# A change to a kernel

A Trainium2 kernel in raw Bass. Each change is traced through the code before it is run; then its result is given, and at the end why.

## The inputs

From the reference program:

~~~python
kernel_name = 'mk_xattn_ffn_d1_seqx_r4_f2c84f'
~~~

The reference program's inputs, by name, type and shape:

~~~text
x: float32 [1, 2048, 256]
ctx_768: float32 [1, 1601, 192]
L0_xattn_Wq: float32 [256, 1024]
L0_xattn_Wk: float32 [192, 1024]
L0_xattn_Wv: float32 [192, 1024]
L0_xattn_Wo: float32 [1024, 256]
L0_xattn_bo: float32 [256]
L0_ffn_router_w: float32 [8, 256]
L0_ffn_w1: float32 [8, 256, 1024]
L0_ffn_b1: float32 [8, 1024]
L0_ffn_w2: float32 [8, 1024, 256]
L0_ffn_b2: float32 [8, 256]
~~~

## The kernel

This version passes the check below. Parts that the changes do not touch are left out, as marked.

~~~python
from contextlib import ExitStack
import concourse.bass as bass
from concourse import mybir
ALU = mybir.AluOpType
ACT = mybir.ActivationFunctionType
AX = mybir.AxisListType
F32 = mybir.dt.float32
F32R = mybir.dt.float32r
BF16 = mybir.dt.bfloat16
I32 = mybir.dt.int32
U32 = mybir.dt.uint32
P = 128
EPS = 1e-5
def raw(ap):
    return ap.bitcast(F32)
class Shapes:
    def __init__(self, x, ctx, wq, router_w, w1):
        self.NT, self.D = x.shape[1], x.shape[2]
        self.NK, self.DC = ctx.shape[1], ctx.shape[2]
        self.DI = wq.shape[1]
        self.DH = 64
        self.H = self.DI // self.DH
        self.TT = self.NT // P
        self.KT = -(-self.NK // P)
        self.NKP = self.KT * P
        self.LAST = self.NK - (self.KT - 1) * P
        self.KD = self.D // P
        self.NP = self.H // 2
        self.QC = 512
# ... lines 30 to 38 stand in the diff
def refine_rstd(dve, var, rstd, tmp, done, count):
    dve.tensor_tensor(tmp, rstd, rstd, ALU.mult).then_inc(done, 1)
    dve.wait_ge(done, count + 1)
    dve.scalar_tensor_tensor(out=tmp, in0=var, scalar=EPS, in1=tmp, op0=ALU.add, op1=ALU.mult).then_inc(done, 1)
    dve.wait_ge(done, count + 2)
    dve.tensor_scalar(tmp, tmp, -0.5, 1.5, ALU.mult, ALU.add).then_inc(done, 1)
# ... lines 45 to 62 stand in the diff
            return ctx.enter_context(nc.sbuf_tensor(name, shape, dt))
        TT, KT, KD, LAST = S.TT, S.KT, S.KD, S.LAST
        HP = P // 2
        x_in = G.x_in
# ... lines 67 to 73 left out
        w_in = [sb(f"w_in{n}", [P, 2, S.DI]) for n in range(2)]
# ... lines 75 to 81 stand in the diff
        s_c, s_cz = sem("p_c_loaded"), sem("p_c_padded")
# ... lines 83 to 88 left out
        s_vev = [sem(f"p_v_copied{i}") for i in range(2)]
# ... lines 90 to 97 stand in the diff
        tjobs = ct + xt
        NTJ = len(tjobs)
        def targets(job):
            src, tiles, k = job
# ... lines 102 to 107 left out
        vjobs = [(kt, half) for kt in range(KT) for half in range(2)]
        LOADS = (48, 16, 48)
        NPJ = 4
        def width(n):
            return S.KC if n < NPJ else S.QC
# ... lines 113 to 122 stand in the diff
                sp.dma_start(c_in[:, 0:KT - 1, 0:S.DC],
                             A["ctx"][0, 0:(KT - 1) * P, :].rearrange("(t p) d -> p t d", p=P)).then_inc(s_c, 16)
                sp.dma_start(c_in[:, 0:KT - 1, S.DC:2 * P],
                             A["ctx"][0, 0:(KT - 1) * P, P:S.DC].rearrange("(t p) d -> p t d", p=P)).then_inc(s_c, 16)
                sp.wait_ge(s_cz, 1)
                sp.dma_start(c_in[0:LAST, KT - 1, 0:S.DC], A["ctx"][0, (KT - 1) * P:S.NK, :]).then_inc(s_c, 16)
                sp.dma_start(c_in[0:LAST, KT - 1, S.DC:2 * P],
                             A["ctx"][0, (KT - 1) * P:S.NK, P:S.DC]).then_inc(s_c, 16)
                def load_split(n, w):
                    sp.dma_start(w_in[n][:, 0, :], A[w][0:P, :]).then_inc(s_w[n], 16)
                    sp.dma_start(w_in[n][0:HP, 1, :], A[w][P:S.DC, :]).then_inc(s_w[n], 16)
                    sp.dma_start(w_in[n][HP:P, 1, :], A[w][P:S.DC, :]).then_inc(s_w[n], 16)
                load_split(0, "wk")
                for g in range(4):
                    t = slice(g * TT // 4, (g + 1) * TT // 4)
                    sp.dma_start(x_in[:, t, :], A["x"][0].rearrange("(t p) d -> p t d", p=P)[:, t, :]).then_inc(s_x[g], 16)
                sp.dma_start(w_in[1][:], A["wq"].rearrange("(k p) n -> p k n", p=P)).then_inc(s_w[1], 16)
                sp.wait_ge(s_wlo, 1)
                load_split(2, "wv")
                def store_weight(n, scr):
                    sp.wait_ge(s_whi, n + 1)
                    sp.wait_ge(s_wlo, n + 1)
                    for k in range(2):
# ... lines 146 to 172 stand in the diff
            @block.gpsimd
            def _(pool):
# ... lines 175 to 181 left out
                pool.affine_select(out=G.pad_bias[:], in_=G.pad_bias[:], compare_op=ALU.is_gt, fill=-10000.0,
# ... lines 183 to 194 stand in the diff
                    pool.tensor_tensor(w_lo[n], w_in[n][:], raw(w_hi[n]), ALU.subtract).then_inc(s_wlo, 1)
            @block.vector
            def _(dve):
                dve.memset(c_in[HP:P, KT - 1, :], 0.0).then_inc(s_cz, 1)
# ... lines 199 to 202 left out
                def lo(j):
# ... lines 204 to 227 left out
                for t in range(TT):
                    dve.tensor_scalar(x_in[:, t, :], x_in[:, t, :], mv[:, t, 0:1], rstd[:, t:t + 1],
                                      ALU.subtract, ALU.mult).then_inc(s_xn, 1)
                for j in range(len(ct), NTJ):
                    for n in proj_before(j):
                        proj_lo(n)
                    lo(j)
                weight_hi(2)
                for n in range(NPJ, 2 * NPJ):
# ... lines 237 to 244 stand in the diff
                    if kt >= VS:
                        dve.wait_ge(s_vst[kt % VS], 16 * (kt // VS))
                    dve.tensor_copy(v_slot[kt % VS][:, 512:1024], ps[4 + (2 * kt + 1) % 4][:]).then_inc(s_vev[1], 1)
                    rough(2 * kt + 1)
            @block.scalar
            def _(act):
                def hi(j):
                    hi_t, lo_t, r0, n = targets(tjobs[j])
                    act.wait_ge(s_ps, j + 1)
# ... lines 254 to 261 stand in the diff
                act.wait_ge(s_mv, TT)
# ... lines 263 to 276 left out
            def _(pe):
# ... lines 278 to 281 left out
                def proj(n):
                    if n >= NPJ:
                        pe.wait_ge(s_stlo, n - NPJ + 1)
                    if n < NPJ:
                        hi, lo, cols = w_hi[0], w_lo[0], slice(n * S.KC, (n + 1) * S.KC)
                        terms = [(hi[:, 0, 0:P], G.c1_hi[:, cols]), (hi[:, 0, 0:P], G.c1_lo[:, cols]), (lo[:, 0, 0:P], G.c1_hi[:, cols]),
                                 (hi[:, 1, 0:P], G.c2[:, cols]), (lo[:, 1, 0:P], G.c2[:, cols])]
                    else:
                        hi, lo, cols = w_hi[1], w_lo[1], slice((n - NPJ) * S.QC, (n - NPJ + 1) * S.QC)
# ... lines 291 to 317 left out
                for j, (kt, half) in enumerate(vjobs):
                    if j < 4:
                        pe.wait_ge(s_stlo, NPJ + j + 1)
                    else:
                        pe.wait_ge(s_vev[half], kt - 1)
                    keys = slice(kt * P, (kt + 1) * P)
                    cols = slice(half * 512, half * 512 + 512)
                    product(ps[4 + j % 4][:], [(c[:, keys], w[:, k, cols]) for c, w, k in (
# ... lines 326 to 346 stand in the diff
        eng.wait_ge(s, count)
# ... lines 348 to 369 stand in the diff
        den_c, rec_c = G.den_c, G.rec_c
        mx = sb("mx", [P, NMU])
# ... lines 372 to 390 stand in the diff
        scores_ready, exp_done, pv_done = sem("scores_ready"), sem("exp_done"), sem("pv_done")
        rough_ready, rough_used = G.rough_ready, G.rough_used
        max_ready, maxt_ready, mrow_ready = (sem(n) for n in ("max_ready", "maxt_ready", "mrow_ready"))
        proj_ready, stage_hi, stage_lo = sem("proj_ready"), sem("stage_hi"), sem("stage_lo")
        summed_dve, summed_pool = sem("summed_dve"), sem("summed_pool")
# ... lines 396 to 409 stand in the diff
                pe.wait_ge(mrow_ready, unit + 1)
            elif s in PROJ_SLOTS and s != PROJ_SLOTS[0]:
                pe.wait_ge(stage_lo, PROJ_JOBS * p + u * len(PROJ_SLOTS) + PROJ_SLOTS.index(s))
            elif s == MROW_SLOT and u < 2 and not last:
# ... lines 414 to 429 stand in the diff
            pe.wait_ge(max_ready, unit + 1)
# ... lines 431 to 441 stand in the diff
            is_q, c = block_of(n)
            if n == 0:
                pe.wait_ge(w_loaded, 32 * pair)
            if is_q:
                cols = slice(c * QC, (c + 1) * QC)
                terms = [(wq_s[:, 2 * part + k, :], xt[:, k, cols])
                         for part, xt in ((0, G.xt_hi), (0, G.xt_lo), (1, G.xt_hi)) for k in range(S.KD)]
            else:
                cols = slice(c * KC, (c + 1) * KC)
                terms = [(wk_s[:, 0, :], G.c1_hi[:, cols]), (wk_s[:, 0, :], G.c1_lo[:, cols]),
                         (wk_s[:, 2, :], G.c1_hi[:, cols]), (wk_s[:, 1, :], G.c2[:, cols]), (wk_s[:, 3, :], G.c2[:, cols])]
# ... lines 453 to 494 stand in the diff
            pool.wait_ge(summed_pool, (unit + 1) * NPL)
# ... lines 496 to 502 left out
        def act_o(act, unit):
            act.wait_ge(pv_done, (unit + 1) * KT)
# ... lines 505 to 510 left out
        def sp_den(sp, unit):
            sp.wait_ge(den_copied, unit + 1)
            for b in range(2):
                sp.dma_start(den_c[8 * b:8 * b + 8, :], den_sb[b * HP:b * HP + 1, :]).then_inc(den_moved, 16)
# ... lines 515 to 517 left out
        def sp_rec(sp, unit):
# ... lines 519 to 521 left out
            for b in range(2):
                sp.dma_start(rec[b * HP:(b + 1) * HP, :], G.rec_scr[b:b + 1, :].to_broadcast([HP, QC])).then_inc(rec_placed, 16)
# ... lines 524 to 537 stand in the diff
            t = tiles[k + 1]
            eng.wait_ge(exp_done, slot + t + 1)
            if k == 0:
                if dve:
                    wait_for(eng, joined, unit)
                else:
                    wait_for(eng, den_ready, unit - 1)
                other = probs[:, (u * KT + tiles[0]) % RING, :]
            else:
# ... lines 547 to 582 stand in the diff
                if s in PROJ_SLOTS and u < 2 and not last:
                    x_wait(pe, p, u, s, last)
                    pe_proj(pe, u * len(PROJ_SLOTS) + PROJ_SLOTS.index(s), p + 1)
# ... lines 586 to 597 stand in the diff
                    by_dve, n = tile_summed((g - RING) % KT)
                    then = p * UNITS + (g - RING) // KT
                    if by_dve:
# ... lines 601 to 607 stand in the diff
                    act_o(act, unit - 1)
                if s == DEN_SLOT and not (first and u == 0):
# ... lines 610 to 643 stand in the diff
            for u in range(UNITS):
                if not (first and u == 0):
                    pool_join(pool, (u - 1) % UNITS, p * UNITS + u - 1)
                for k in range(NPL):
# ... lines 648 to 684 stand in the diff
        G.last_dve_rec = lambda dve: dve_rec(dve, NP * UNITS - 1)
        G.last_sp_rec = lambda sp: sp_rec(sp, NP * UNITS - 1)
# ... lines 687 to 738 stand in the diff
                pool_pair(pool, 0, first=True)
                with pool.Fori(1, NP) as p:
                    pool_pair(pool, p)
                pool_join(pool, UNITS - 1, NP * UNITS - 1)
def phase_output(nc, S, A, G, sem, out):
    TT, D, E, NP, QC = S.TT, S.D, S.E, S.NP, S.QC
# ... lines 745 to 747 left out
    with ExitStack() as ctx:
        def sb(name, shape, dt=F32):
            return ctx.enter_context(nc.sbuf_tensor(name, shape, dt))
        wo_hi, wo_lo = G.wo_hi, G.wo_lo
# ... lines 752 to 783 left out
        with nc.Block() as block:
# ... lines 785 to 814 left out
            def _(pool):
# ... lines 816 to 819 left out
                def lo(b):
# ... lines 821 to 832 left out
            def _(act):
                def hi(b):
# ... lines 835 to 861 left out
            def _(dve):
                def lo(b):
# ... lines 864 to 954 left out
RT = 104
SEARCH_BITS = 30
def phase_experts(nc, S, A, G, sem, out):
    TT, D, E, HT, KD, CAP = S.TT, S.D, S.E, S.HT, S.KD, S.CAP
    ST = -(-CAP // RT)
    TAIL = CAP - (ST - 1) * RT
# ... lines 961 to 965 left out
    rows = [RT] * (ST - 1) + [TAIL]
    with ExitStack() as ctx:
        def sb(name, shape, dt=F32):
            return ctx.enter_context(nc.sbuf_tensor(name, shape, dt))
        def ps(name, shape):
# ... lines 971 to 975 left out
        part = sb("part", [P, 3], BF16)
# ... lines 977 to 979 left out
        before = sb("before", [P, P], BF16)
# ... lines 981 to 984 left out
        tile_no, slot = sb("tile_no", [P, E, TT]), sb("slot", [P, E, TT], BF16)
# ... lines 986 to 1088 left out
        def pe_xgt(pe, e, i, b, n):
# ... lines 1090 to 1096 left out
            bank, tiles = groups[n]
# ... lines 1098 to 1101 left out
        def act_xgt(act, e, n):
            act.wait_ge(xgt_ready, TJ * e + n + 1)
            src, hi, _ = xgt_views(n)
            act.activation(hi, src, ACT.Copy).then_inc(xgt_hi_done, 1)
        def dve_xgt(dve, e, n):
            dve.wait_ge(xgt_hi_done, TJ * e + n + 1)
            src, hi, lo = xgt_views(n)
# ... lines 1109 to 1133 left out
        def pe_y(pe, e, b, j):
# ... lines 1135 to 1138 left out
            bank = (ST * b + j) % 2
# ... lines 1140 to 1368 left out
def build(nc, A, out, debug=None):
    S = Shapes(A["x"], A["ctx"], A["wq"], A["router_w"], A["w1"])
    G = Shared()
    with ExitStack() as top:
        def sem(name):
# ... lines 1374 to 1381 stand in the diff
        G.table = nc.dram_tensor("table", [S.NT, S.D + S.E], F32).ap()
        G.ident = top.enter_context(nc.sbuf_tensor("ident", [P, P], F32))
        G.ones = top.enter_context(nc.sbuf_tensor("ones", [P, P], F32))
        G.pad_bias = top.enter_context(nc.sbuf_tensor("pad_bias", [P, 1], F32))
        G.scores = top.enter_context(nc.sbuf_tensor("scores", [P, S.E, S.TT], F32))
        G.b1_t = top.enter_context(nc.sbuf_tensor("b1_t", [P, S.E * S.HT], F32))
# ... lines 1388 to 1399 stand in the diff
                def sb(name, shape, dt=F32R):
# ... lines 1401 to 1411 stand in the diff
            if debug is None:
                phase_output(nc, S, A, G, sem, out)
        if debug is None:
            phase_experts(nc, S, A, G, sem, out)
# ... lines 1416 to 1418 left out
def kernel(**inputs):
# ... lines 1420 to 1423 left out
    arrays, A = {}, {}
    for name, short in _INS.items():
        a = _np.ascontiguousarray(inputs[name])
        arrays[f"in_{short}"] = a
        A[short] = nc.dram_tensor(f"in_{short}", a.shape, mybir.dt.from_np(a.dtype), kind="ExternalInput").ap()
# ... lines 1429 to 1432 left out
~~~

## The check

Each version is built for the chip and then run in the instruction-level simulator with its race detector on. The run must end, and the outputs must be finite and agree with the reference within bounds. A version can fail by a data race, a semaphore race, a deadlock, NaN or inf, wrong values, a read of memory that it has not written, or a refusal by the build. The simulator fills memory that was never written with NaN and refuses most reads of bytes that still belong to an earlier tile.

## Change 1, to the kernel above

~~~diff
--- before.py
+++ after.py
@@ -30,9 +30,12 @@
         self.QB = self.NT // self.QC
         self.UQ = 2 * self.QC
         self.KC = self.NKP // 4
-        self.MC = 402
-        self.MS = [0, self.MC - 2, self.NK - 2 * self.MC + 2, self.NK - self.MC]
-        assert self.MS[2] <= self.MS[1] + self.MC and self.DC == P + P // 2
+        self.MC = 512
+        self.MF = self.NK // self.MC
+        self.MT = self.NK - self.MF * self.MC
+        self.MT += self.MT % 2
+        self.QT = self.QC // P
+        assert self.QT * self.MT <= self.MC and self.DC == P + P // 2
         self.E, self.HID = router_w.shape[0], w1.shape[2]
         self.HT = self.HID // P
         self.CAP = int(self.NT * 2.0 / self.E) + 1
@@ -45,18 +48,27 @@
     dve.wait_ge(done, count + 3)
     dve.tensor_tensor(rstd, rstd, tmp, ALU.mult).then_inc(done, 1)
     dve.wait_ge(done, count + 4)
-def head_parts(S, G, hd):
-    HP = P // 2
-    q1, q2, k1, k2 = G.q1[hd], G.q2[hd], G.k1[hd], G.k2[hd]
-    return ((q1[0:HP, :], G.q_scr, 0), (q1[HP:P, :], G.q_scr, 0), (q2[0:HP, :], G.q_scr, 1),
-            (k1[0:HP, :], G.k_scr, 0), (k1[HP:P, :], G.k_scr, 1), (k2[0:HP, :], G.k_scr, 0))
-MJOBS = 32
+def rows_of(hd):
+    return slice(hd * (P // 2), (hd + 1) * (P // 2))
+MJOBS = 13
 ROUGH_LEAD = 2
-def rough_scores(S, G, pe, bank, hd, half, j):
-    q0, k0 = half * S.UQ + (j // 4) * P, S.MS[j % 4]
-    pe.matmul(bank[:, 0:S.MC], G.q1[hd][:, q0:q0 + P], G.k1[hd][:, k0:k0 + S.MC], start=True, stop=True).then_inc(G.rough_ready, 1)
-def rough_max(S, G, dve, bank, j):
-    dve.tensor_reduce(G.mx_part[:, j // 4, j % 4:j % 4 + 1], bank[:, 0:S.MC], AX.X, ALU.max).then_inc(G.rough_used, 1)
+def rough_scores(S, G, pe, bank, b, hd, c, j):
+    rows, q0 = rows_of(hd), c * S.QC
+    if j < MJOBS - 1:
+        t, k0 = q0 + (j // S.MF) * P, (j % S.MF) * S.MC
+        last = pe.matmul(bank[:, 0:S.MC], G.q_hi[b][rows, t:t + P], G.k_hi[b][rows, k0:k0 + S.MC], start=True, stop=True)
+    else:
+        for i in range(S.QT):
+            last = pe.matmul(bank[:, i * S.MT:(i + 1) * S.MT], G.q_hi[b][rows, q0 + i * P:q0 + (i + 1) * P],
+                             G.k_hi[b][rows, S.NK - S.MT:S.NK], start=True, stop=True)
+    last.then_inc(G.rough_ready[hd], 1)
+def rough_max(S, G, dve, bank, hd, j):
+    part = G.mx_part[:, hd * S.QT:(hd + 1) * S.QT, :]
+    if j < MJOBS - 1:
+        dve.tensor_reduce(part[:, j // S.MF, j % S.MF:j % S.MF + 1], bank[:, 0:S.MC], AX.X, ALU.max).then_inc(G.rough_used[hd], 1)
+    else:
+        dve.tensor_reduce(part[:, :, S.MF], bank[:, 0:S.QT * S.MT].rearrange("p (t k) -> p t k", k=S.MT), AX.X,
+                          ALU.max).then_inc(G.rough_used[hd], 1)
 def phase_prologue(nc, S, A, G, sem):
     with ExitStack() as ctx:
         def sb(name, shape, dt=F32):
@@ -75,7 +87,6 @@
         w_in.append(w_in[0])
         w_hi = [sb(f"w_hi{n}", [P, 2, S.DI], F32R)[:] for n in range(2)] + [G.wo_hi[:].rearrange("p (k a) n -> p k (a n)", k=2)]
         w_lo = [sb(f"w_lo{n}", [P, 2, S.DI], F32R)[:] for n in range(2)] + [G.wo_lo[:].rearrange("p (k a) n -> p k (a n)", k=2)]
-        v_st = G.v_st
         ps = [ctx.enter_context(nc.psum_tensor(f"pro_ps{i}", [P, 512], F32)) for i in range(8)]
         VS = KT * 2 * P // S.DI
         v_slot = [c_in[:].rearrange("p t c -> p (t c)")[:, i * S.DI:(i + 1) * S.DI] for i in range(VS)]
@@ -90,8 +101,7 @@
         s_vst = [sem(f"p_v_stored{i}") for i in range(VS)]
         s_id, s_ones = sem("p_ident"), sem("p_ones")
         s_rows = sem("p_rows")
-        s_proj, s_sthi, s_stlo, s_head = sem("p_proj_ready"), sem("p_stage_hi"), sem("p_stage_lo"), sem("p_head_loaded")
-        s_sst = [sem(f"p_stage_stored{i}") for i in range(2)]
+        s_proj, s_sthi, s_stlo = sem("p_proj_ready"), sem("p_stage_hi"), sem("p_stage_lo")
         ident = G.ident
         xt = [("x", range(4 * g, 4 * g + 4), k) for g in range(TT // 4) for k in range(KD)]
         ct = [("c", range(4 * g, min(4 * g + 4, KT)), k) for g in range(-(-KT // 4)) for k in range(2)]
@@ -113,10 +123,12 @@
         def proj_before(j):
             return {len(ct): (0, 1), len(ct) + 4: (2, 3)}.get(j, ())
         def rough_after(j):
-            first = len(vjobs) - MJOBS // 2 - ROUGH_LEAD
-            return [2 * (j - first) + i for i in range(2)] if first <= j < first + MJOBS // 2 else []
+            first = len(vjobs) - MJOBS - ROUGH_LEAD
+            return [j - first] if first <= j < first + MJOBS else []
         def stage(n, part):
-            return v_st[:, part, (n % 2) * S.QC:(n % 2) * S.QC + width(n)].bitcast(F32R)
+            if n < NPJ:
+                return (G.k_hi, G.k_lo)[part][0][:, n * S.KC:(n + 1) * S.KC]
+            return (G.q_hi, G.q_lo)[part][0][:, (n - NPJ) * S.QC:(n - NPJ + 1) * S.QC]
         with nc.Block() as block:
             @block.sync
             def _(sp):
@@ -146,27 +158,15 @@
                         for part, w in ((0, w_hi[n]), (1, w_lo[n])):
                             sp.dma_start(scr[:, :, part, k, :].rearrange("h p c -> p h c"),
                                          raw(w[:, k, :]).rearrange("p (h c) -> p h c", c=P)).then_inc(s_wst, 16)
-                def store_blocks(blocks, scr, w):
-                    for c, n in enumerate(blocks):
-                        sp.wait_ge(s_stlo, n + 1)
-                        for part in range(2):
-                            sp.dma_start(scr[0, part, :, c * w:(c + 1) * w], raw(stage(n, part))).then_inc(s_sst[n % 2], 16)
                 def store_v(kt):
                     sp.wait_ge(s_vev[0], kt + 1)
                     sp.wait_ge(s_vev[1], kt + 1)
                     sp.dma_start(G.v_scr[:, kt, :], v_slot[kt % VS]).then_inc(s_vst[kt % VS], 16)
                 store_weight(0, G.wk_scr)
-                store_blocks(range(NPJ), G.k_scr, S.KC)
-                store_blocks(range(NPJ, 2 * NPJ), G.q_scr, S.QC)
-                for b in range(2):
-                    sp.wait_ge(s_sst[b], 32 * NPJ)
-                for dst, scr, part in head_parts(S, G, 0):
-                    sp.dma_start(raw(dst), scr[0, part, 0:HP, :]).then_inc(s_head, 16)
                 for kt in range(KT):
                     store_v(kt)
                     if kt == KT // 2:
                         store_weight(1, G.wq_scr)
-                sp.wait_ge(s_head, 96)
                 sp.wait_ge(s_wst, 128)
                 for i in range(VS):
                     sp.wait_ge(s_vst[i], 16 * len(range(i, KT, VS)))
@@ -183,12 +183,12 @@
                                    base=LAST, pattern=[[0, 1]], channel_multiplier=-1).then_inc(s_ones, 1)
                 pool.wait_ge(s_id, 2)
                 pool.wait_ge(s_ones, 3)
-                n = 0
-                for b in range(2):
-                    for rows, value in ((G.k2[b][HP:P, :], 0.0), (G.q2[b][HP:P, :], 0.0), (G.k2[b][HP:HP + 1, 0:S.NK], 1.0)):
-                        pool.memset(raw(rows), value).then_inc(s_rows, 1)
-                        n += 1
-                        pool.wait_ge(s_rows, n)
+                pool.memset(raw(G.m_rows[:]), 0.0).then_inc(s_rows, 1)
+                pool.memset(raw(G.ones_row[:]), 0.0).then_inc(s_rows, 1)
+                pool.wait_ge(s_rows, 2)
+                for hd in range(2):
+                    pool.memset(raw(G.ones_row[hd * HP:hd * HP + 1, :]), 1.0).then_inc(s_rows, 1)
+                    pool.wait_ge(s_rows, 3 + hd)
                 for n in range(3):
                     pool.wait_ge(s_w[n], LOADS[n])
                     pool.wait_ge(s_whi, n + 1)
@@ -237,8 +237,9 @@
                     proj_lo(n)
                 def rough(job):
                     for j in rough_after(job):
-                        dve.wait_ge(G.rough_ready, j + 1)
-                        rough_max(S, G, dve, ps[j % 2], j)
+                        for hd in range(2):
+                            dve.wait_ge(G.rough_ready[hd], j + 1)
+                            rough_max(S, G, dve, ps[hd], hd, j)
                 for kt in range(KT):
                     rough(2 * kt)
                     dve.wait_ge(s_v, 2 * kt + 2)
@@ -254,8 +255,6 @@
                     act.activation(hi_t, ps[j % 4][:, 0:n], ACT.Copy).then_inc(s_hi, 1)
                 def proj_hi(n):
                     act.wait_ge(s_proj, n + 1)
-                    if n >= 2:
-                        act.wait_ge(s_sst[n % 2], 32 * (n // 2))
                     act.activation(stage(n, 0), ps[4 + n % 4][:, 0:width(n)], ACT.Copy).then_inc(s_sthi, 1)
                 for j in range(len(ct)):
                     hi(j)
@@ -326,21 +325,21 @@
                         (G.c1_hi, w_hi[2], 0), (G.c1_lo, w_hi[2], 0), (G.c1_hi, w_lo[2], 0), (G.c2, w_hi[2], 1),
                         (G.c2, w_lo[2], 1))]).then_inc(s_v, 1)
                     for r in rough_after(j):
-                        if r == 0:
-                            pe.wait_ge(s_head, 96)
-                        if r >= 2:
-                            pe.wait_ge(G.rough_used, r - 1)
-                        rough_scores(S, G, pe, ps[r % 2], 0, 0, r)
+                        for hd in range(2):
+                            if r == 0:
+                                pe.wait_ge(s_stlo, 2 * NPJ)
+                            else:
+                                pe.wait_ge(G.rough_used[hd], r)
+                            rough_scores(S, G, pe, ps[hd], 0, hd, 0, r)
 UNITS = 4
 LAG = 2
 RING = 4
-DVE_TILES = (2, 5, 9, 12)
-POOL_TILES = (0, 1, 3, 4, 6, 7, 8, 10, 11)
+DVE_TILES = (2, 3, 7, 12)
+POOL_TILES = (0, 1, 4, 5, 6, 8, 9, 10, 11)
 PROJ_SLOTS = (4, 6, 8, 10)
 DEN_SLOT, MROW_SLOT = 3, 11
 REC_SLOT, NORM_SLOT = 7, 12
 MAHEAD = 3
-PLACES = 3
 PROJ_JOBS = 2 * len(PROJ_SLOTS)
 def wait_for(eng, s, count):
     if not (isinstance(count, int) and count <= 0):
@@ -348,22 +347,25 @@
 def tile_summed(t):
     tiles = DVE_TILES if t in DVE_TILES else POOL_TILES
     return t in DVE_TILES, max(tiles.index(t), 1)
+def rough_job(u, s, last):
+    ahead = 1 if s < MJOBS - MAHEAD else 2
+    if last and u + ahead >= UNITS:
+        return None
+    return (s + MAHEAD) % MJOBS, ahead
 def phase_attention(nc, S, A, G, sem):
-    KT, DH, NP, UQ, QC, KC, MC = S.KT, S.DH, S.NP, S.UQ, S.QC, S.KC, S.MC
+    KT, DH, NP, UQ, QC, KC = S.KT, S.DH, S.NP, S.UQ, S.QC, S.KC
     HP = P // 2
     SLOTS = UNITS * KT
     SCALE = float(DH) ** -0.5
-    NMU = UQ // P
+    NMU = 2 * S.QT
     ND, NPL = len(DVE_TILES) - 1, len(POOL_TILES) - 1
-    assert SLOTS % RING == 0
+    assert SLOTS % RING == 0 and KT == MJOBS and UNITS == S.QB
     with ExitStack() as ctx:
         def sb(name, shape, dt=F32):
             return ctx.enter_context(nc.sbuf_tensor(name, shape, dt))
         wq_s = sb("wq_s", [P, 4, P], F32R)
         wk_s = sb("wk_s", [P, 4, P], F32R)
-        st_hi = sb("st_hi", [P, 2, QC], F32R)
-        st_lo = sb("st_lo", [P, 2, QC], F32R)
-        probs = sb("probs", [P, RING, UQ])
+        probs = G.x_in[:].rearrange("p t d -> p (t d)").rearrange("p (r q) -> p r q", r=RING)
         acc_d = sb("acc_d", [P, UQ])
         acc_p = sb("acc_p", [P, 2, UQ])
         den_sb = G.den_sb
@@ -372,19 +374,19 @@
         m_row = sb("m_row", [NMU, P], F32R)
         o_n = G.v_st[:, 0, :].rearrange("p (a q) -> p a q", a=2)
         o_sb, rec = G.v_st[:, 1, 0:QC], G.v_st[:, 1, QC:2 * QC]
-        vh = [sb(f"vh{b}", [P, KT, DH]) for b in range(2)]
-        G.k1.append(sb("k1_1", [P, S.NKP], F32R))
-        G.q1.append(sb("q1_1", [P, S.NT], F32R))
-        k1, q1 = G.k1, G.q1
-        k2, q2 = G.k2, G.q2
+        v0 = sb("v0", [P, NP * S.D])
+        v = [v0[:, 0:KT * P].rearrange("p (t d) -> p t d", d=P), sb("v1", [P, KT, P])[:]]
+        wo_in = v0[:].rearrange("p (h d) -> p h d", d=S.D)
+        G.k_hi.append(sb("k_hi1", [P, S.NKP], F32R)[:])
+        G.k_lo.append(sb("k_lo1", [P, S.NKP], F32R)[:])
+        G.q_hi.append(sb("q_hi1", [P, S.NT], F32R)[:])
+        G.q_lo.append(sb("q_lo1", [P, S.NT], F32R)[:])
+        k_hi, k_lo, q_hi, q_lo = G.k_hi, G.k_lo, G.q_hi, G.q_lo
         ps_s = ctx.enter_context(nc.psum_tensor("ps_s", [P, 2, 2 * QC], F32))
         ps_m = ctx.enter_context(nc.psum_tensor("ps_m", [P, 2, QC], F32))
         ps_o = ctx.enter_context(nc.psum_tensor("ps_o", [P, QC], F32))
         ps_x = ctx.enter_context(nc.psum_tensor("ps_x", [P, QC], F32))
-        w_loaded = sem("w_loaded")
-        qk_loaded = [sem(f"qk_loaded{b}") for b in range(2)]
-        v_loaded = [sem(f"v_loaded{b}") for b in range(2)]
-        stage_stored = [sem(f"stage_stored{b}") for b in range(2)]
+        w_loaded, v_loaded = sem("w_loaded"), [sem(f"v_loaded{b}") for b in range(2)]
         mrow_placed = sem("mrow_placed")
         o_stored = [sem(f"o_stored{b}") for b in range(2)]
         den_moved, rec_stored, rec_placed = sem("den_moved"), sem("rec_stored"), sem("rec_placed")
@@ -396,14 +398,6 @@
         joined = sem("joined")
         wo_loaded, wo_hi_done, wo_split = sem("wo_loaded"), sem("wo_hi_done"), sem("wo_split")
         den_ready, den_copied, rec_ready, o_copied, o_ready = sem("den_ready"), sem("den_copied"), sem("rec_ready"), sem("o_copied"), sem("o_ready")
-        def rough_places():
-            return [(j, j * KT * PLACES // MJOBS) for j in range(MJOBS)]
-        def rough_jobs(u, s, last):
-            ahead = 1 if s < KT - MAHEAD else 2
-            place = (s + MAHEAD) % KT
-            if last and u + ahead >= UNITS:
-                return []
-            return [(j, ahead, at % PLACES) for j, at in rough_places() if at // PLACES == place]
         def x_wait(pe, p, u, s, last):
             unit = UNITS * p + u
             if s == DEN_SLOT:
@@ -414,16 +408,19 @@
                 pe.wait_ge(stage_lo, PROJ_JOBS * p + (u + 1) * len(PROJ_SLOTS))
             else:
                 wait_for(pe, den_copied, unit)
-        def pe_rough(pe, hd, half, j, count):
-            wait_for(pe, rough_used, count - 1)
-            rough_scores(S, G, pe, ps_m[:, j % 2, :], hd, half, j)
+        def pe_rough(pe, b, c, j, count):
+            for hd in range(2):
+                wait_for(pe, rough_used[hd], count)
+                rough_scores(S, G, pe, ps_m[:, hd, :], b, hd, c, j)
         def dve_rough(dve, j, unit, count):
             if j == 0:
                 wait_for(dve, max_ready, unit)
-            dve.wait_ge(rough_ready, count + 1)
-            rough_max(S, G, dve, ps_m[:, j % 2, :], j)
+            for hd in range(2):
+                dve.wait_ge(rough_ready[hd], count + 1)
+                rough_max(S, G, dve, ps_m[:, hd, :], hd, j)
         def dve_max(dve, unit):
-            dve.wait_ge(rough_used, (unit + 1) * MJOBS)
+            for hd in range(2):
+                dve.wait_ge(rough_used[hd], (unit + 1) * MJOBS)
             wait_for(dve, maxt_ready, unit)
             dve.tensor_reduce(mx[:], G.mx_part[:], AX.X, ALU.max).then_inc(max_ready, 1)
         def pe_maxt(pe, unit):
@@ -431,11 +428,13 @@
             pe.transpose(ps_x[0:NMU, 0:P], mx[:], G.ident[:]).then_inc(maxt_ready, 1)
         def act_mrow(act, unit):
             act.wait_ge(maxt_ready, unit + 1)
-            wait_for(act, mrow_placed, 16 * unit)
+            wait_for(act, mrow_placed, 32 * unit)
             act.activation(m_row[:], ps_x[0:NMU, 0:P], ACT.Copy, scale=-1.0).then_inc(mrow_ready, 1)
-        def sp_mrow(sp, unit, hd, half):
+        def sp_mrow(sp, unit, u):
             sp.wait_ge(mrow_ready, unit + 1)
-            sp.dma_start(raw(q2[hd][HP:HP + 1, half * UQ:(half + 1) * UQ]), raw(m_row[:])).then_inc(mrow_placed, 16)
+            for hd in range(2):
+                sp.dma_start(raw(G.m_rows[hd * HP:hd * HP + 1, u % 2, :]),
+                             raw(m_row[hd * S.QT:(hd + 1) * S.QT, :])).then_inc(mrow_placed, 16)
         def block_of(n):
             return n % 2 == 0, n // 2
         def pe_proj(pe, n, pair):
@@ -453,42 +452,45 @@
             for i, (w, m) in enumerate(terms):
                 last = pe.matmul(ps_x[:, 0:QC if is_q else KC], w, m, start=(i == 0), stop=(i == len(terms) - 1))
             last.then_inc(proj_ready, 1)
-        def act_proj(act, n, count):
-            w = QC if block_of(n)[0] else KC
+        def stage(n, b):
+            is_q, c = block_of(n)
+            w = QC if is_q else KC
+            return w, [x[b][:, c * w:(c + 1) * w] for x in ((q_hi, q_lo) if is_q else (k_hi, k_lo))]
+        def act_proj(act, n, b, count):
+            w, (hi, lo) = stage(n, b)
             act.wait_ge(proj_ready, count + 1)
-            wait_for(act, stage_stored[n % 2], 16 * (count - n % 2))
-            act.activation(st_hi[:, n % 2, 0:w], ps_x[:, 0:w], ACT.Copy).then_inc(stage_hi, 1)
-        def dve_proj(dve, n, count):
-            w = QC if block_of(n)[0] else KC
+            act.activation(hi, ps_x[:, 0:w], ACT.Copy).then_inc(stage_hi, 1)
+        def dve_proj(dve, n, b, count):
+            w, (hi, lo) = stage(n, b)
             dve.wait_ge(stage_hi, count + 1)
-            dve.tensor_tensor(st_lo[:, n % 2, 0:w], ps_x[:, 0:w], raw(st_hi[:, n % 2, 0:w]), ALU.subtract).then_inc(stage_lo, 1)
-        def sp_proj(sp, n, pair, count):
-            is_q, c = block_of(n)
-            sp.wait_ge(stage_lo, count + 1)
-            scr, w = (G.q_scr, QC) if is_q else (G.k_scr, KC)
-            for part, st in ((0, st_hi), (1, st_lo)):
-                sp.dma_start(scr[pair, part, :, c * w:(c + 1) * w], raw(st[:, n % 2, 0:w])).then_inc(stage_stored[n % 2], 16)
+            dve.tensor_tensor(lo, ps_x[:, 0:w], raw(hi), ALU.subtract).then_inc(stage_lo, 1)
         def sp_load_w(sp, pair):
             sp.dma_start(raw(wq_s[:]), G.wq_scr[pair].rearrange("p a k c -> p (a k) c")).then_inc(w_loaded, 16)
             sp.dma_start(raw(wk_s[:]), G.wk_scr[pair].rearrange("p a k c -> p (a k) c")).then_inc(w_loaded, 16)
-        def sp_load_head(sp, pair, hd):
-            sp.dma_start(vh[hd][:], G.v_scr.rearrange("p t (h d) -> h p t d", d=DH)[2 * pair + hd]).then_inc(v_loaded[hd], 16)
-            rows = slice(hd * HP, (hd + 1) * HP)
-            if not (isinstance(pair, int) and pair == 0 and hd == 0):
-                for n, (dst, scr, part) in enumerate(head_parts(S, G, hd)):
-                    if hd == 0 and n % 3 == 0:
-                        sp.wait_ge(stage_stored[n // 3], 16 * PROJ_JOBS * pair)
-                    sp.dma_start(raw(dst), scr[pair, part, rows, :]).then_inc(qk_loaded[hd], 16)
-        def pe_pv(pe, g, slot, unit, pair):
-            hd, s = g // (2 * KT), g % KT
+        def sp_load_v(sp, pair, b):
+            sp.dma_start(v[b], G.v_scr.rearrange("p t (h d) -> h p t d", d=P)[pair]).then_inc(v_loaded[b], 16)
+        def pe_scores(pe, g, u, s, b, unit):
+            keys, qs = slice(s * P, (s + 1) * P), slice(u * QC, (u + 1) * QC)
+            for n, (k, q) in enumerate(((k_hi, q_hi), (k_lo, q_hi), (k_hi, q_lo))):
+                for hd in range(2):
+                    r = rows_of(hd)
+                    pe.matmul(ps_s[:, g % 2, hd * QC:(hd + 1) * QC], k[b][r, keys], q[b][r, qs], start=(n == 0), stop=False)
+            if s == 0:
+                pe.wait_ge(mrow_placed, 32 * (unit + 1))
+            for hd in range(2):
+                r = rows_of(hd)
+                pe.matmul(ps_s[:, g % 2, hd * QC:(hd + 1) * QC], G.ones_row[r, :], G.m_rows[r, u % 2, :],
+                          start=False, stop=True).then_inc(scores_ready, 1)
+        def pe_pv(pe, g, slot, unit, pair, b):
+            s = g % KT
             pe.wait_ge(exp_done, slot + 1)
             if s == 0:
-                if g % (2 * KT) == 0:
-                    pe.wait_ge(v_loaded[hd], 16 * (pair + 1))
+                if g == 0:
+                    pe.wait_ge(v_loaded[b], 8 * (pair + 2 - b))
                 wait_for(pe, o_copied, unit)
-            for b in range(2):
-                last = pe.matmul(ps_o[b * HP:b * HP + DH, :], vh[hd][:, s, :], probs[:, g % RING, b * QC:(b + 1) * QC],
-                                 start=(s == 0), stop=(s == KT - 1))
+            for hd in range(2):
+                last = pe.matmul(ps_o[hd * HP:hd * HP + DH, :], v[b][:, s, hd * DH:(hd + 1) * DH],
+                                 probs[:, g % RING, hd * QC:(hd + 1) * QC], start=(s == 0), stop=(s == KT - 1))
             last.then_inc(pv_done, 1)
         def pool_join(pool, u, unit):
             pool.wait_ge(summed_dve, (unit + 1) * ND)
@@ -524,14 +526,11 @@
         def dve_norm(dve, unit, u):
             dve.wait_ge(rec_placed, 32 * (unit + 1))
             dve.wait_ge(o_copied, unit + 1)
-            wait_for(dve, o_stored[u % 2], 16 * (unit - u % 2))
+            wait_for(dve, o_stored[u % 2], 8 * (unit - u % 2))
             dve.tensor_tensor(o_n[:, u % 2, :], o_sb, rec, ALU.mult).then_inc(o_ready, 1)
         def sp_store_o(sp, unit, pair, u):
-            hd, q0 = u // 2, (u % 2) * UQ
             sp.wait_ge(o_ready, unit + 1)
-            for b in range(2):
-                sp.dma_start(G.o_scr[pair, hd * HP:(hd + 1) * HP, q0 + b * QC:q0 + (b + 1) * QC],
-                             o_n[b * HP:(b + 1) * HP, u % 2, :]).then_inc(o_stored[u % 2], 16)
+            sp.dma_start(G.o_scr[pair, :, u * QC:(u + 1) * QC], o_n[:, u % 2, :]).then_inc(o_stored[u % 2], 16)
         def add_tile(eng, k, u, unit, slot, dve=False):
             tiles, done = (DVE_TILES, summed_dve) if dve else (POOL_TILES, summed_pool)
             acc = acc_d[:] if dve else acc_p[:, u % 2, :]
@@ -547,36 +546,23 @@
                 eng.wait_ge(done, unit * (len(tiles) - 1) + k)
                 other = acc
             eng.tensor_tensor(acc, other, probs[:, (u * KT + t) % RING, :], ALU.add).then_inc(done, 1)
-        def pe_pair(pe, p, first=False, last=False):
+        def pe_pair(pe, p, b, first=False, last=False):
             for g in range(SLOTS):
                 u, s = divmod(g, KT)
-                hd, half = divmod(u, 2)
                 unit, slot = p * UNITS + u, p * SLOTS + g
-                jobs = rough_jobs(u, s, last)
-                def rough(place):
-                    for j, ahead, at in jobs:
-                        if at != place:
-                            continue
-                        nu = (u + ahead) % UNITS
-                        if j == 0 and nu % 2 == 0:
-                            pe.wait_ge(qk_loaded[nu // 2], 96 * (p + (u + ahead) // UNITS + (nu // 2)))
-                        pe_rough(pe, *divmod(nu, 2), j, (unit + ahead) * MJOBS + j)
-                rough(0)
-                if s == 0:
-                    pe.wait_ge(mrow_placed, 16 * (unit + 1))
+                job = rough_job(u, s, last)
                 if not (first and g < 2):
                     pe.wait_ge(exp_done, slot - 1)
-                keys = slice(s * P, (s + 1) * P)
-                for b in range(2):
-                    qs = slice(half * UQ + b * QC, half * UQ + (b + 1) * QC)
-                    out = ps_s[:, g % 2, b * QC:(b + 1) * QC]
-                    pe.matmul(out, k1[hd][:, keys], q1[hd][:, qs], start=True, stop=False)
-                    mm = pe.matmul(out, k2[hd][:, keys], q2[hd][:, qs], start=False, stop=True)
-                    if b:
-                        mm.then_inc(scores_ready, 1)
-                    rough(b + 1)
+                pe_scores(pe, g, u, s, b, unit)
+                if job:
+                    j, ahead = job
+                    other = u + ahead >= UNITS
+                    if j == 0 and u + ahead == UNITS:
+                        pe.wait_ge(stage_lo, PROJ_JOBS * (p + 1))
+                    pe_rough(pe, 1 - b if other else b, (u + ahead) % UNITS, j, (unit + ahead) * MJOBS + j)
                 if not (first and g < LAG):
-                    pe_pv(pe, (g - LAG) % SLOTS, slot - LAG, p * UNITS + (g - LAG) // KT, p if g >= LAG else p - 1)
+                    pe_pv(pe, (g - LAG) % SLOTS, slot - LAG, p * UNITS + (g - LAG) // KT, p if g >= LAG else p - 1,
+                          b if g >= LAG else 1 - b)
                 if s == DEN_SLOT and not (first and u == 0):
                     x_wait(pe, p, u, s, last)
                     pe_den(pe, (u - 1) % UNITS, unit - 1)
@@ -586,12 +572,12 @@
                 if s == MROW_SLOT and not (last and u == UNITS - 1):
                     x_wait(pe, p, u, s, last)
                     pe_maxt(pe, unit + 1)
-        def act_pair(act, p, first=False, last=False):
+        def act_pair(act, p, b, first=False, last=False):
             for g in range(SLOTS):
                 u, s = divmod(g, KT)
                 if last and u == 1 and s == 1:
                     act.wait_ge(wo_loaded, 16)
-                    act.activation(G.wo_hi[:], G.wo_in, ACT.Copy).then_inc(wo_hi_done, 1)
+                    act.activation(G.wo_hi[:], wo_in, ACT.Copy).then_inc(wo_hi_done, 1)
                 unit, slot = p * UNITS + u, p * SLOTS + g
                 if not (first and g < RING):
                     act.wait_ge(pv_done, slot - RING + 1)
@@ -601,7 +587,7 @@
                         act.wait_ge(summed_dve, then * ND + n)
                     else:
                         act.wait_ge(summed_pool, then * NPL + n)
-                act.wait_ge(scores_ready, slot + 1)
+                act.wait_ge(scores_ready, 2 * slot + 2)
                 act.activation(probs[:, g % RING, :], ps_s[:, g % 2, :], ACT.Exp,
                                bias=G.pad_bias[:, 0:1] if s == KT - 1 else 0.0, scale=SCALE).then_inc(exp_done, 1)
                 if s == LAG - 1 and not (first and u == 0):
@@ -610,34 +596,31 @@
                     act_den(act, unit - 1)
                 if s in PROJ_SLOTS and u < 2 and not last:
                     n = u * len(PROJ_SLOTS) + PROJ_SLOTS.index(s)
-                    act_proj(act, n, PROJ_JOBS * p + n)
+                    act_proj(act, n, 1 - b, PROJ_JOBS * p + n)
                 if s == MROW_SLOT and not (last and u == UNITS - 1):
                     act_mrow(act, unit + 1)
-        def dve_pair(dve, p, first=False, last=False):
+        def dve_pair(dve, p, b, first=False, last=False):
             for g in range(SLOTS):
                 u, s = divmod(g, KT)
                 unit, slot = p * UNITS + u, p * SLOTS + g
-                jobs = rough_jobs(u, s, last)
+                job = rough_job(u, s, last)
                 if s == KT - MAHEAD and not (last and u == UNITS - 1):
                     dve_max(dve, unit + 1)
-                def rough(*places):
-                    for j, ahead, at in jobs:
-                        if at in places:
-                            dve_rough(dve, j, unit + ahead, (unit + ahead) * MJOBS + j)
-                rough(0)
                 if s == 0 and not (first and u == 0):
                     add_tile(dve, ND - 1, (u - 1) % UNITS, unit - 1, slot - KT, dve=True)
                 if s - 1 in DVE_TILES[1:]:
                     add_tile(dve, DVE_TILES.index(s - 1) - 1, u, unit, slot - s, dve=True)
                 if s - 1 in PROJ_SLOTS and u < 2 and not last:
                     n = u * len(PROJ_SLOTS) + PROJ_SLOTS.index(s - 1)
-                    dve_proj(dve, n, PROJ_JOBS * p + n)
-                rough(1, 2)
+                    dve_proj(dve, n, 1 - b, PROJ_JOBS * p + n)
+                if job:
+                    j, ahead = job
+                    dve_rough(dve, j, unit + ahead, (unit + ahead) * MJOBS + j)
                 if s == REC_SLOT and not (first and u == 0):
                     dve_rec(dve, unit - 1)
                 if last and u == 1 and s == 2:
                     dve.wait_ge(wo_hi_done, 1)
-                    dve.tensor_tensor(G.wo_lo[:], G.wo_in, raw(G.wo_hi[:]), ALU.subtract).then_inc(wo_split, 1)
+                    dve.tensor_tensor(G.wo_lo[:], wo_in, raw(G.wo_hi[:]), ALU.subtract).then_inc(wo_split, 1)
                 if s == NORM_SLOT and not (first and u == 0):
                     dve_norm(dve, unit - 1, (u - 1) % UNITS)
         def pool_pair(pool, p, first=False):
@@ -648,37 +631,28 @@
                     add_tile(pool, k, u, p * UNITS + u, p * SLOTS + u * KT)
         def sp_ahead(sp, u):
             if u == 0:
-                sp.dma_start(G.wo_in, A["wo"].rearrange("(h p) n -> p h n", p=P)).then_inc(wo_loaded, 16)
+                sp.dma_start(wo_in, A["wo"].rearrange("(h p) n -> p h n", p=P)).then_inc(wo_loaded, 16)
             if u == 2:
-                sp.wait_ge(wo_split, 1)
                 for b in range(2):
-                    sp.wait_ge(o_stored[b], 64 * (NP - 1) + 32 * (1 - b))
+                    sp.wait_ge(o_stored[b], 32 * (NP - 1) + 16 * (1 - b))
                 sp.dma_start(G.ot0[:, 0:NP - 1, :], G.o_scr[0:NP - 1, :, 0:QC].rearrange("h p q -> p h q")).then_inc(G.ot_ahead, 16)
-        def sp_pair(sp, p, first=False, last=False):
+        def sp_pair(sp, p, b, first=False, last=False):
             if not last:
                 wait_for(sp, proj_ready, PROJ_JOBS * p)
                 sp_load_w(sp, p + 1)
             if not first:
                 sp.wait_ge(pv_done, p * SLOTS)
-                sp_load_head(sp, p, 1)
+            if not last:
+                sp_load_v(sp, p + 1, 1 - b)
             for u in range(UNITS):
                 unit = p * UNITS + u
                 if last:
                     sp_ahead(sp, u)
-                if u == 2 and not last:
-                    sp.wait_ge(pv_done, p * SLOTS + 2 * KT)
-                    sp_load_head(sp, p + 1, 0)
-                blocks = range(u * len(PROJ_SLOTS), (u + 1) * len(PROJ_SLOTS)) if u < 2 and not last else []
                 if not (first and u == 0):
                     sp_den(sp, unit - 1)
-                for n in blocks[:1]:
-                    sp_proj(sp, n, p + 1, PROJ_JOBS * p + n)
-                if not (first and u == 0):
                     sp_rec(sp, unit - 1)
-                for n in blocks[1:]:
-                    sp_proj(sp, n, p + 1, PROJ_JOBS * p + n)
                 if not (last and u == UNITS - 1):
-                    sp_mrow(sp, unit + 1, *divmod((u + 1) % UNITS, 2))
+                    sp_mrow(sp, unit + 1, u + 1)
                 if not (first and u == 0):
                     sp_store_o(sp, unit - 1, p if u else p - 1, (u - 1) % UNITS)
         G.last_den = lambda sp: sp_den(sp, NP * UNITS - 1)
@@ -687,52 +661,45 @@
         G.last_norm = lambda dve: dve_norm(dve, NP * UNITS - 1, UNITS - 1)
         def last_store(sp):
             sp_store_o(sp, NP * UNITS - 1, NP - 1, UNITS - 1)
-            sp.wait_ge(o_stored[1], 64 * NP)
+            sp.wait_ge(o_stored[1], 32 * NP)
         G.last_store = last_store
+        def all_pairs(eng, pair):
+            pair(eng, 0, 0, first=True)
+            with eng.Fori(0, NP // 2 - 1) as i:
+                pair(eng, 2 * i + 1, 1)
+                pair(eng, 2 * i + 2, 0)
+            pair(eng, NP - 1, 1, last=True)
         with nc.Block() as block:
             @block.sync
             def _(sp):
-                sp_load_head(sp, 0, 0)
-                sp_mrow(sp, 0, 0, 0)
-                sp_load_head(sp, 0, 1)
-                sp_pair(sp, 0, first=True)
-                with sp.Fori(1, NP - 1) as p:
-                    sp_pair(sp, p)
-                sp_pair(sp, NP - 1, last=True)
+                sp_load_v(sp, 0, 0)
+                sp_mrow(sp, 0, 0)
+                all_pairs(sp, sp_pair)
                 for b in range(2):
-                    sp.wait_ge(o_stored[b], 64 * NP - 32 * b)
+                    sp.wait_ge(o_stored[b], 32 * NP - 16 * b)
                 sp.wait_ge(G.ot_ahead, 16)
             @block.tensor
             def _(pe):
                 pe_maxt(pe, 0)
-                for j, ahead in [(j, 1) for j, at in rough_places() if at // PLACES < MAHEAD]:
+                for j in range(MAHEAD):
                     pe_rough(pe, 0, 1, j, MJOBS + j)
-                pe_pair(pe, 0, first=True)
-                with pe.Fori(1, NP - 1) as p:
-                    pe_pair(pe, p)
-                pe_pair(pe, NP - 1, last=True)
+                all_pairs(pe, pe_pair)
                 for g in range(SLOTS - LAG, SLOTS):
-                    pe_pv(pe, g, (NP - 1) * SLOTS + g, NP * UNITS - 1, NP - 1)
+                    pe_pv(pe, g, (NP - 1) * SLOTS + g, NP * UNITS - 1, NP - 1, 1)
                 pe.wait_ge(den_copied, NP * UNITS - 1)
                 pe_den(pe, UNITS - 1, NP * UNITS - 1)
             @block.scalar
             def _(act):
                 act_mrow(act, 0)
-                act_pair(act, 0, first=True)
-                with act.Fori(1, NP - 1) as p:
-                    act_pair(act, p)
-                act_pair(act, NP - 1, last=True)
+                all_pairs(act, act_pair)
                 act_o(act, NP * UNITS - 1)
                 act_den(act, NP * UNITS - 1)
             @block.vector
             def _(dve):
                 dve_max(dve, 0)
-                for j, ahead in [(j, 1) for j, at in rough_places() if at // PLACES < MAHEAD]:
+                for j in range(MAHEAD):
                     dve_rough(dve, j, 1, MJOBS + j)
-                dve_pair(dve, 0, first=True)
-                with dve.Fori(1, NP - 1) as p:
-                    dve_pair(dve, p)
-                dve_pair(dve, NP - 1, last=True)
+                all_pairs(dve, dve_pair)
                 add_tile(dve, ND - 1, UNITS - 1, NP * UNITS - 1, NP * SLOTS - KT, dve=True)
             @block.gpsimd
             def _(pool):
@@ -1374,8 +1341,6 @@
             return top.enter_context(nc.semaphore(name))
         G.wq_scr = nc.dram_tensor("wq_scr", [S.NP, P, 2, 2, P], F32).ap()
         G.wk_scr = nc.dram_tensor("wk_scr", [S.NP, P, 2, 2, P], F32).ap()
-        G.q_scr = nc.dram_tensor("q_scr", [S.NP, 2, P, S.NT], F32).ap()
-        G.k_scr = nc.dram_tensor("k_scr", [S.NP, 2, P, S.NKP], F32).ap()
         G.v_scr = nc.dram_tensor("v_scr", [P, S.KT, S.DI], F32).ap()
         G.rec_scr = nc.dram_tensor("rec_scr", [2, S.QC], F32).ap()
         G.o_scr = nc.dram_tensor("o_scr", [S.NP, P, S.NT], F32).ap()
@@ -1388,12 +1353,11 @@
         with ExitStack() as first:
             def lasting(name, shape, dt=F32R):
                 return first.enter_context(nc.sbuf_tensor(name, shape, dt))
-            G.x_in = lasting("x_in", [P, S.TT, S.D], F32)
-            G.wo_in = G.x_in[:, 0:S.NP, :]
+            q0 = lasting("q0", [P, 2, S.NT])
             G.v_st = lasting("v_st", [P, 2, S.DI], F32)
             G.den_sb = lasting("den_sb", [P, S.QC], F32)
             G.den_c, G.rec_c = (lasting(n, [16, 2 * S.QC // 16], F32) for n in ("den_c", "rec_c"))
-            G.ot0 = G.x_in[:].rearrange("p t d -> p (t d)").rearrange("p (h q) -> p h q", q=S.QC)
+            G.ot0 = raw(q0[:]).rearrange("p a n -> p (a n)").rearrange("p (h q) -> p h q", q=S.QC)
             G.wo_hi, G.wo_lo = lasting("wo_hi", [P, S.NP, S.D]), lasting("wo_lo", [P, S.NP, S.D])
             G.ot_ahead = sem("ot_ahead")
             with ExitStack() as att:
@@ -1401,11 +1365,14 @@
                     return att.enter_context(nc.sbuf_tensor(name, shape, dt))
                 G.xt_hi, G.xt_lo = sb("xt_hi", [P, S.KD, S.NT]), sb("xt_lo", [P, S.KD, S.NT])
                 G.c1_hi, G.c1_lo, G.c2 = sb("c1_hi", [P, S.NKP]), sb("c1_lo", [P, S.NKP]), sb("c2", [P, S.NKP])
-                G.k2 = [sb(f"k2_{b}", [P, S.NKP]) for b in range(2)]
-                G.q2 = [sb(f"q2_{b}", [P, S.NT]) for b in range(2)]
-                G.k1, G.q1 = [sb("k1_0", [P, S.NKP])], [sb("q1_0", [P, S.NT])]
+                G.x_in = sb("x_in", [P, S.TT, S.D], F32)
+                k0 = sb("k0", [P, 2, S.NKP])
+                G.k_hi, G.k_lo = [k0[:, 0, :]], [k0[:, 1, :]]
+                G.q_hi, G.q_lo = [q0[:, 0, :]], [q0[:, 1, :]]
+                G.m_rows, G.ones_row = sb("m_rows", [P, 2, S.QC]), sb("ones_row", [P, P])
                 G.mx_part = sb("mx_part", [P, S.UQ // P, 4], F32)
-                G.rough_ready, G.rough_used = sem("rough_ready"), sem("rough_used")
+                G.rough_ready = [sem(f"rough_ready{hd}") for hd in range(2)]
+                G.rough_used = [sem(f"rough_used{hd}") for hd in range(2)]
                 phase_prologue(nc, S, A, G, sem)
                 if debug != "prologue":
                     phase_attention(nc, S, A, G, sem)
~~~

### Trace

**1. Hunks in order.**
- Shapes: MC 402→512; adds MF, MT, QT.
- Helpers: `head_parts` goes; `rough_scores`/`rough_max` run per head, 13 jobs instead of 32.
- Prologue: `stage` points into `G.k_hi/k_lo/q_hi/q_lo`; `s_head`, `s_sst` and `store_blocks` go; Pool memsets become `m_rows`/`ones_row`.
- Attention setup: `DVE_TILES` (2,3,7,12); `probs` is a view of `x_in`; `v0`/`v1` hold pair values; buffer-1 q/k tiles.
- Helpers and pair loops: a new `pe_scores`; counts 32, 8, 2; `rough_job`; a parity argument `b`; `all_pairs`.
- Build: `q0` lasting, `ot0` a view of it; `x_in` moves into `att`; q_scr/k_scr go.

**2. Sizes.** `KT == MJOBS` gives KT=13, NKP=1664, KC=416. `UNITS == S.QB` gives NT=2048 and TT=16. The 512-column halves give DI=1024, NP=8. `probs` with r=4 needs 16·D/4=UQ=1024, so D=256. The old assert bounds NK at 1604, so MF=3, MT is at most 68, and 4·68=272 fits MC. Jobs are 4·3+1=13. `v0` is 2048 wide against 13·128=1664. `ot0` is 4096/512=8 head pairs. All shapes fit.

**3. Does the row maximum cover every key?** Jobs 0–11 write `part[:, j // 3, j % 3]` over keys 0–1535. Job 12 writes `part[:, :, 3]`, four query tiles over the last MT keys, from a [P,4,MT] view. Rows `hd*4` to `hd*4+3` of mx_part are per head, so `m_row[hd*4:(hd+1)*4]` is 4×128=512 queries, sent to `m_rows[hd*64, u%2, :]`. Sizes and order agree.

**4. Are the scores the same sum?** Before: hi·hi+lo·hi in one matmul, hi·lo plus the max row in another. Now `((k_hi, q_hi), (k_lo, q_hi), (k_hi, q_lo))`, then ones times m_rows. The zeroed rows add nothing. Padded keys now also receive −max, but their projection is zero and `pad_bias` is −10000, so their exponential stays at zero.

**5. Do two row tiles share a bank?** The Trainium skill's PSUM page warns that different row tiles may not write one bank at once. Head 0 uses partitions 0–63 and head 1 uses 64–127. Scores go to `hd*QC:(hd+1)*QC`, 2 KiB each, hence separate banks. Rough uses `ps_m[:, hd, :]` or `ps[hd]`, also separate. Job 12 puts four `start=True` matmuls into one bank from one row tile at disjoint columns, none accumulating later, so clearing the bits costs nothing. The PV column tiles write disjoint partitions of `ps_o`.

**6. Unwritten memory.** `pool.memset(raw(G.m_rows[:]), 0.0)` and the same for `ones_row` cover both whole tiles; `s_rows` 2 precedes the 1.0 rows, then 3 and 4 are awaited. k0 receives 4·416 columns, q0 receives 4·512, both parts. Buffer 1 is filled in pair 0, by eight projections. The left-out `proj_lo` is taken to write `stage(n, 1)`, since `s_stlo` counts it.

**7. Prologue rough.** first=26−13−2=11, so r=0 follows vjob 11 and r=12 follows vjob 23. PE waits `s_stlo` 8 for r=0, when the DVE has passed every `lo(j)` and banks 0 and 1 are free. For r=1 it waits `rough_used[hd]` 1, which the DVE gives after copying kt=5. DVE `rough(12)` precedes its wait for `s_v` 14, and PE issues r=1 right after vjob 12. No cycle forms, and both heads end at 13.

**8. Rough in attention.** Unit 1 takes j=0..2 before the pairs and j=3..12 at s=0..9. At s=10 `dve_max(unit+1)` precedes job 0 of unit+2, whose `max_ready` wait is unit+2, just supplied. At u=2, s=10, PE waits `stage_lo` 8(p+1) before touching buffer 1−b; the eighth `dve_proj` falls at u=1, s=11. In the last pair jobs stop at u=2, s=9, identically on PE and DVE.

**9. Are q/k overwritten while pair p−1 reads them?** `act_proj` writes buffer 1−b after `proj_ready`, incremented by a PE matmul issued after all of pair p−1's scores and rough products. The Trainium skill's TensorE page says matmuls complete in program order. `dve_proj` follows through `stage_hi`.

**10. m_rows slots.** Unit+1 writes slot (u+1)%2, last read by unit−1. `mrow_ready` follows `pe_maxt` at s=11 of unit, behind those reads. `act_mrow` for unit+1 waits 32·(unit+1), both earlier transfers, so m_row is free. PE waits 32·(unit+1) at s=0 before the max term.

**11. V and wo.** Pair 0 waits 8·2=16 on `v_loaded[0]`; pair 1 waits 8·2=16 on `[1]`; pair 6 waits 64; pair 7 waits 64. Loads number four each. The load into 1−b follows `pv_done` p·52, when pair p−1's reads are finished. `wo_in` enters v0 in pair 7 after pv_done 364, and pair 7 reads v1.

**12. ot0 over q0.** At pair 7, u=2, SP waits o_stored 32·7+16=240 and 224. Those stores follow pair 6's PV products, hence its scores; pair 7 and its rough work use buffer 1. `wo_split` is no longer needed there because wo_in is elsewhere. The norm wait 8·(unit−u%2) is 16 per earlier unit of that parity. The final counts are 256 and 240, then 256 in `last_store`.

**13. Could the new sums deadlock?** Tile 3 is added at DVE slot 4, after `joined` unit. Pool's join needs the DVE's slot-0 add, which precedes slot 4. Act slot 6 waits `summed_dve` 1 from slot 4. PE's rough at slot 5 waits the DVE's rough at slot 4, behind exp 3 only. Tile 7 is added at slot 8, and tile 12 at slot 0 of the next unit. The order is acyclic. `scores_ready` rises by 2 a slot and is awaited at 2·slot+2.

**14. SP order.** Per unit: den, rec (DVE s=7), mrow (s=11), store (s=12). Each waits on an earlier point than the next. `Fori(0, 3)` gives pairs 1–6 with parities 1,0, then pair 7 with 1.

**15. Space and legality.** `att` loses about 10 KiB net, attention's own tiles about 1.5 KiB; the lasting total is unchanged. Matmul operands start at partitions 0 or 64, allowed row positions. On fp32r in a 64-row tile the Trainium skill does not say anything that forbids it.

**16. Weighing.** No fault was found. The riskiest new access is the transfer into `ot0` over q0, closed by `sp.wait_ge(o_stored[b], 32 * (NP - 1) + 16 * (1 - b))`. Remaining doubt lies in left-out users of the moved names and in row-tiled fp32r. The forecast is a pass.

Verdict before the run: it passes the check (chance of passing: 82 in 100).

### Result

The version passed the check. It also gave the right result on a Trainium2 chip.

## Why change 1 passed

A near version failed with a semaphore race:

~~~text
SemaphoreRace: PE (I-1245) waits for semaphore $139 v_loaded >= 16, which can be met by SP (I-856) (incremented it to 16) and also by SP (I-862) (incremented it to 32): on hardware the wait may pass after either.
~~~

From that version to this one:

~~~diff
--- before.py
+++ after.py
@@ -387,5 +387,5 @@
         ps_o = ctx.enter_context(nc.psum_tensor("ps_o", [P, QC], F32))
         ps_x = ctx.enter_context(nc.psum_tensor("ps_x", [P, QC], F32))
-        w_loaded, v_loaded = sem("w_loaded"), sem("v_loaded")
+        w_loaded, v_loaded = sem("w_loaded"), [sem(f"v_loaded{b}") for b in range(2)]
         mrow_placed = sem("mrow_placed")
         o_stored = [sem(f"o_stored{b}") for b in range(2)]
@@ -469,5 +469,5 @@
             sp.dma_start(raw(wk_s[:]), G.wk_scr[pair].rearrange("p a k c -> p (a k) c")).then_inc(w_loaded, 16)
         def sp_load_v(sp, pair, b):
-            sp.dma_start(v[b], G.v_scr.rearrange("p t (h d) -> h p t d", d=P)[pair]).then_inc(v_loaded, 16)
+            sp.dma_start(v[b], G.v_scr.rearrange("p t (h d) -> h p t d", d=P)[pair]).then_inc(v_loaded[b], 16)
         def pe_scores(pe, g, u, s, b, unit):
             keys, qs = slice(s * P, (s + 1) * P), slice(u * QC, (u + 1) * QC)
@@ -487,5 +487,5 @@
             if s == 0:
                 if g == 0:
-                    pe.wait_ge(v_loaded, 16 * (pair + 1))
+                    pe.wait_ge(v_loaded[b], 8 * (pair + 2 - b))
                 wait_for(pe, o_copied, unit)
             for hd in range(2):
~~~

The easiest place to break is the V double buffer. SP issues `sp_load_v(sp, 0, 0)`, and then `sp_pair` for pair 0 reaches `sp_load_v(sp, p + 1, 1 - b)` under `if not last:`. Its guard `sp.wait_ge(pv_done, p * SLOTS)` stands under `if not first:`, so the loads of pairs 0 and 1 can be in flight together.

In the near version both incremented one `v_loaded`. The message shows the wait for 16 (I-1245) being met by I-856 (to 16) or I-862 (to 32): by those values the first two loads, since `sp_load_v` is what increments it. The rule is in the message. The Trainium skill's DMA page gives the mechanism: each engine's completion posts its own increment, so a later transfer can fill the count of an earlier one.

Here `v_loaded` is a list, and the load does `.then_inc(v_loaded[b], 16)`. PE's `8 * (pair + 2 - b)` gives 16 for pairs 0 and 1, 32 for pairs 2 and 3, and 64 for pairs 6 and 7. The next load on the same semaphore is issued by pair p for pair p+1 only after `pv_done` reaches 52·p. By then PE has passed its `v_loaded` wait for pair p−1. So one load per semaphore is in flight, and the buffer's reads are over too.

The near version's effect on a chip was not run.

The trace in hindsight. The forecast was right. Step 11 came closest: its counts 16, 16, 64, 64 are right, but it never asked whether two loads in flight could meet one wait.

Step 11 passes over pair 0 in "The load into 1−b follows `pv_done` p·52": there the count is 0 and the wait is skipped by `if not first:`, and that is the load which raced in the near version. Step 13 is false in "behind exp 3 only": that DVE slot also waits for `joined` in `add_tile` and for `rough_ready`.

Step 6 rested on the left-out `proj_lo`. Step 16 ranked `ot0` as riskiest, not `v_loaded`. The build settles space; the chip's right result answers the fp32r row-tile doubt for this run.

To carry over. When a change prefetches a second buffer before the first load's wait has passed, check that the two loads do not count on one DMA semaphore on which a wait takes the count of one load alone, unless the second is ordered after the first load's increments. With one semaphore per buffer, check also that each next load on it is ordered behind the previous wait or behind the increments which that wait counts.
